# A change to a kernel

A Trainium2 kernel in Tile for eight cores. Each change is traced through the code before it is run; then its result is given, and at the end why.

## The inputs

From the reference program:

~~~python
kernel_name = 'mk_flamingo_gated_d2_seqx_r4_942aef'
~~~

The reference program's inputs, by name, type and shape, before any split over the cores:

~~~text
x: bfloat16 [64, 128, 256]
ctx_1024: bfloat16 [64, 128, 256]
g_xattn: bfloat16 [2]
g_ffn: bfloat16 [2]
L0_xattn_W_qkv: bfloat16 [256, 768]
L0_xattn_W_proj: bfloat16 [256, 256]
L0_xattn_b_proj: bfloat16 [256]
L0_ffn_router_w: bfloat16 [8, 256]
L0_ffn_w1: bfloat16 [8, 256, 1024]
L0_ffn_b1: bfloat16 [8, 1024]
L0_ffn_w2: bfloat16 [8, 1024, 256]
L0_ffn_b2: bfloat16 [8, 256]
L1_xattn_wq: bfloat16 [256, 256]
L1_xattn_wk: bfloat16 [256, 256]
L1_xattn_wv: bfloat16 [256, 256]
L1_xattn_wo: bfloat16 [256, 256]
L1_ffn_gate_W: bfloat16 [256, 4]
L1_ffn_gate_b: bfloat16 [4]
L1_ffn_W1: bfloat16 [4, 256, 256]
L1_ffn_b1: bfloat16 [4, 256]
L1_ffn_g1: bfloat16 [4, 256]
L1_ffn_be1: bfloat16 [4, 256]
L1_ffn_W2: bfloat16 [4, 256, 256]
L1_ffn_b2: bfloat16 [4, 256]
L1_ffn_g2: bfloat16 [4, 256]
L1_ffn_be2: bfloat16 [4, 256]
~~~

## The kernel

This version passes the check below.

~~~python
import numpy as np
from contextlib import ExitStack
from concourse import bass, mybir
BF = mybir.dt.bfloat16
HF = mybir.dt.float16
F32 = mybir.dt.float32
I32 = mybir.dt.int32
U32 = mybir.dt.uint32
ACT = mybir.ActivationFunctionType
OP = mybir.AluOpType
AX = mybir.AxisListType
ENG = mybir.EngineType
NB = 8
D = 256
H = 16
NE = 8
CAP = 1536.0
NX = 7
NT = NE + NX
NS = 5
FAST = True
def input_shard_spec():
    return {
        "x": (("core_a", "core_b", "hbm"), None, None),
        "ctx_1024": (("core_a", "core_b", "hbm"), None, None),
    }
def kernel(tc, ins, outs):
    nc = tc.nc
    out = outs[0][:, :, :]
    ins = {k: v[tuple(slice(None) for _ in v.shape)] for k, v in ins.items()}
    ctx = ExitStack()
    with ctx:
        _body(ctx, tc, nc, ins, out)
def _body(ctx, tc, nc, ins, out):
    V, S, G, T = nc.vector, nc.scalar, nc.gpsimd, nc.tensor
    cp = ctx.enter_context(tc.tile_pool(name="const", bufs=1))
    wk = ctx.enter_context(tc.tile_pool(name="work", bufs=2))
    w3 = ctx.enter_context(tc.tile_pool(name="work3", bufs=3))
    w1p = ctx.enter_context(tc.tile_pool(name="work1", bufs=1))
    sm = ctx.enter_context(tc.tile_pool(name="small", bufs=6))
    dr = ctx.enter_context(tc.tile_pool(name="dram", bufs=1, space=bass.MemoryType.DRAM))
    import ml_dtypes
    eye = np.eye(128, dtype=np.float32)
    cidb = nc.inline_tensor(eye.astype(ml_dtypes.bfloat16), name="c_identb")
    cidh = nc.inline_tensor(eye.astype(np.float16), name="c_identh")
    ctri = nc.inline_tensor(np.triu(np.ones((128, 128), np.float32), 1).astype(ml_dtypes.bfloat16), name="c_tri")
    clow = nc.inline_tensor(np.tril(np.ones((8, 8), np.float32), -1), name="c_low")
    ident = cp.tile([128, 128], BF, name="ident")
    identh = cp.tile([128, 128], HF, name="identh")
    tri = cp.tile([128, 128], BF, name="tri")
    cx = cp.tile([128, NB, D], BF, name="cx")
    xb = cp.tile([128, NB, D], BF, name="xb")
    wqkv = cp.tile([128, 2, 3 * D], BF, name="wqkv")
    cxr = ins["ctx_1024"].rearrange("b s d -> s b d")
    nc.sync.dma_start(out=ident[:], in_=cidb[:, :])
    nc.scalar.dma_start(out=xb[:], in_=ins["x"].rearrange("b s d -> s b d"))
    for i in range(2):
        nc.sync.dma_start(out=cx[:, 4 * i:4 * i + 4], in_=cxr[:, 4 * i:4 * i + 4])
    nc.sync.dma_start(out=wqkv[:], in_=ins["L0_xattn_W_qkv"].rearrange("(k p) n -> p k n", p=128))
    nc.scalar.dma_start(out=identh[:], in_=cidh[:, :])
    def load(shape, name, src, dt=BF, pool=cp):
        t = pool.tile(shape, dt, name=name)
        nc.sync.dma_start(out=t[:], in_=src)
        return t
    wp0 = load([128, 2, D], "wp0", ins["L0_xattn_W_proj"].rearrange("(k p) n -> p k n", p=128))
    gg = cp.tile([128, 4], BF, name="gg")
    nc.sync.dma_start(out=gg[:, 0:2], in_=ins["g_xattn"][None, :].to_broadcast([128, 2]))
    nc.sync.dma_start(out=gg[:, 2:4], in_=ins["g_ffn"][None, :].to_broadcast([128, 2]))
    def zrow(shape, name, rows_, src, pool=cp):
        t = pool.tile(shape, BF, name=name)
        V.memset(t[:], 0.0)
        nc.sync.dma_start(out=t[0:rows_, :], in_=src)
        return t
    brow = zrow([128, D], "brow", 1, ins["L0_xattn_b_proj"][None, :])
    rows = cp.tile([128, 128], BF, name="rows")
    V.memset(rows[:], 0.0)
    nc.sync.dma_start(out=rows[80:96, :], in_=ins["L0_ffn_router_w"].rearrange("e (m f) -> (e m) f", f=128))
    nc.sync.dma_start(out=rows[0:64, :], in_=ins["L0_ffn_b1"].rearrange("e (m f) -> (e m) f", f=128))
    nc.sync.dma_start(out=rows[64:72, :], in_=ins["L1_ffn_g1"].rearrange("e (m f) -> (e m) f", f=128))
    nc.sync.dma_start(out=rows[72:80, :], in_=ins["L1_ffn_be1"].rearrange("e (m f) -> (e m) f", f=128))
    nc.sync.dma_start(out=tri[:], in_=ctri[:, :])
    w4 = cp.tile([128, 4, 2, D], BF, name="w4")
    for i, n in enumerate(["wk", "wv", "wq", "wo"]):
        nc.sync.dma_start(out=w4[:, i], in_=ins["L1_xattn_" + n].rearrange("(k p) n -> p k n", p=128))
    pid = nc.sync.partition_id()
    lowm = cp.tile([128, 8], F32, name="lowm")
    nc.sync.dma_start(out=lowm[:], in_=clow[bass.ds(pid, 1), :].to_broadcast([128, 8]))
    ewx = ExitStack()
    ewp = ewx.enter_context(tc.tile_pool(name="expw", bufs=1))
    w1 = ewp.tile([128, NE, 2, 1024], BF, name="w1")
    w2 = ewp.tile([128, NE, 8, D], BF, name="w2")
    for e in range(NE):
        nc.sync.dma_start(out=w1[:, e], in_=ins["L0_ffn_w1"][e].rearrange("(k p) n -> p k n", p=128))
        nc.sync.dma_start(out=w2[:, e], in_=ins["L0_ffn_w2"][e].rearrange("(m p) n -> p m n", p=128))
    b2bc = load([128, NE * D], "b2bc", ins["L0_ffn_b2"].rearrange("(o e) f -> o (e f)", o=1).to_broadcast([128, NE * D]))
    gwt = load([128, 2, 4], "gwt", ins["L1_ffn_gate_W"].rearrange("(k p) n -> p k n", p=128))
    gbb = load([128, 4], "gbb", ins["L1_ffn_gate_b"][None, :].to_broadcast([128, 4]))
    xl_d = dr.tile([NB * 128, D], HF, name="xl_d")
    ys_d = dr.tile([NT * 128, D], HF, name="ys_d")
    ones = cp.tile([128, 128], BF, name="ones")
    V.memset(ones[:], 1.0)
    onesf = cp.tile([128, 1], F32, name="onesf")
    V.memset(onesf[:], 1.0)
    e0 = cp.tile([128, 128], HF, name="e0")
    V.memset(e0[:], 0.0)
    V.memset(e0[0:1, :], 1.0)
    nhalf = cp.tile([128, 8], F32, name="nhalf")
    V.memset(nhalf[:], -0.5)
    iot8 = cp.tile([128, 8], F32, name="iot8")
    G.iota(iot8[:], pattern=[[1, 8]], base=0, channel_multiplier=0, allow_small_or_imprecise_dtypes=True)
    iotl = cp.tile([128, 128], HF, name="iotl")
    G.iota(iotl[:], pattern=[[1, 128]], base=0, channel_multiplier=0, allow_small_or_imprecise_dtypes=True)
    iott = cp.tile([128, NT], F32, name="iott")
    G.iota(iott[:], pattern=[[1, NT]], base=0, channel_multiplier=0, allow_small_or_imprecise_dtypes=True)
    tokid = cp.tile([128, NB], F32, name="tokid")
    G.iota(tokid[:], pattern=[[128, NB]], base=0, channel_multiplier=1, allow_small_or_imprecise_dtypes=True)
    iotx = cp.tile([128, NX], F32, name="iotx")
    G.iota(iotx[:], pattern=[[1, NX]], base=0, channel_multiplier=0, allow_small_or_imprecise_dtypes=True)
    tg = cp.tile([128, 4], F32, name="tg")
    S.activation(tg[:], gg[:], ACT.Tanh)
    rTf = cp.tile([128, 128], F32, name="rTf")
    b1T, g1T, be1T = rTf[:, 0:64], rTf[:, 64:72], rTf[:, 72:80]
    rwT = cp.tile([128, 2, 8], BF, name="rwT")
    wpj = cp.tile([128, 2, 2, D], HF, name="wpj")
    brs = cp.tile([128, D], HF, name="brs")
    wq = cp.tile([128, 2, 2, 2, D], BF, name="wq")
    V.memset(wq[:, 0], 0.0)
    G.memset(wq[:, 1], 0.0)
    cxT = cp.tile([128, 2, NB * 128], HF, name="cxT")
    w4T = cp.tile([128, 4, 2, D], BF, name="w4T")
    kT = cp.tile([128, 2, 2, NB * 128], HF, name="kT")
    va = cp.tile([128, 2, NB, H, 17], HF, name="va")
    G.memset(va[:, :, :, :, 16:17], 1.0)
    X = cp.tile([128, NB, D], F32, name="X")
    Xs = [X]
    rds = cp.tile([128, 2, NB, H], F32, name="rds")
    xl = cp.tile([128, NB, D], HF, name="xl")
    L = cp.tile([128, NB, NE], F32, name="L")
    mx8 = cp.tile([128, NB, 8], F32, name="mx8")
    ix8 = cp.tile([128, NB, 8], U32, name="ix8")
    oh = cp.tile([128, NB, NE], BF, name="oh")
    ohs = cp.tile([128, NB + 1, NE], BF, name="ohs")
    V.memset(ohs[:, 0], 0.0)
    slf = cp.tile([128, NB], F32, name="slf")
    lof = cp.tile([128, NB], F32, name="lof")
    Am = cp.tile([128, NB, 128], HF, name="Am")
    def wq_prep(l, eng):
        for hf in range(2):
            for k in range(2):
                src = wqkv[:, k, 0:D] if l == 0 else w4T[:, 2, k]
                eng(wq[:, l, k, hf].rearrange("p (g c) -> p g c", c=32)[:, :, hf * 16:hf * 16 + 16],
                    src.rearrange("p (g c) -> p g c", c=32)[:, :, hf * 16:hf * 16 + 16])
    def k_prep(l, ps, g, c, eng):
        pk_ = ps.tile([128, 512], F32, name="pk", tag="kv")
        for k in range(2):
            lhs = wqkv[:, k, D + g * 128:D + (g + 1) * 128] if l == 0 else w4T[:, 0, k, g * 128:(g + 1) * 128]
            T.matmul(pk_[:], lhs, cxT[:, k, c * 512:(c + 1) * 512], start=(k == 0), stop=(k == 1))
        eng(kT[:, l, g, c * 512:(c + 1) * 512], pk_[:])
    def v_prep(l, ps, b, eng):
        pv = ps.tile([128, 2, D], F32, name="pv", tag="kv")
        for j in range(2):
            for k in range(2):
                rhs = wqkv[:, k, 2 * D:3 * D] if l == 0 else w4T[:, 1, k, :]
                T.matmul(pv[:, j], cxT[:, k, (b + j) * 128:(b + j + 1) * 128], rhs, start=(k == 0), stop=(k == 1))
        eng(va[:, l, b:b + 2, :, 0:16], pv[:].rearrange("p b (h d) -> p b h d", d=16))
    def tr2(ps, src, dst, eng):
        tp = ps.tile([128, 2, 128], HF, name="tp")
        for k in range(2):
            T.transpose(tp[:, k], src[:, k * 128:(k + 1) * 128], identh[:])
        eng(dst, tp[:])
    def rstd(rs, var):
        G.tensor_scalar_add(rs, var, 1e-5)
        G.tensor_tensor(rs, rs, nhalf[:, 0:rs.shape[-1]], OP.pow)
    def ln_stats(src_list, n):
        mv = sm.tile([128, n, 2], F32, name="mv%d" % n)
        for i, src in enumerate(src_list):
            st = sm.tile([128, 6], F32, name="st")
            V.bn_stats(st[:], src)
            V.bn_aggr(mv[:, i], st[:])
        rs = sm.tile([128, n], F32, name="rs%d" % n)
        rstd(rs[:], mv[:, :, 1])
        return mv, rs
    def a_xn(l, b, src, mv, rs):
        xn = wk.tile([128, D], HF, name="xn")
        V.tensor_scalar(xn[:], src, mv, rs, OP.subtract, OP.mult)
        return xn
    def a_xt(ps, xn):
        xnT = wk.tile([128, 2, 128], HF, name="xnT")
        tr2(ps, xn, xnT[:], V.tensor_copy)
        return xnT
    def a_q(l, ps, xnT):
        pq = ps.tile([128, 2, 2, 128], F32, name="pq")
        for hf in range(2):
            for g in range(2):
                for k in range(2):
                    T.matmul(pq[:, hf, g], wq[:, l, k, hf, g * 128:(g + 1) * 128], xnT[:, k], start=(k == 0), stop=(k == 1))
        qT = wk.tile([128, 2, 2, 128], HF, name="qT")
        S.copy(qT[:], pq[:])
        return qT
    def attn_q(l, ps, src, mv, rs):
        return a_q(l, ps, a_xt(ps, a_xn(l, 0, src, mv, rs)))
    def a_s(l, st_ps, b, qT, jp):
        bs = slice(b * 128, (b + 1) * 128)
        sps = st_ps.tile([128, 2, 2, 2, 128], F32, name="sps")
        for g in range(2):
            for jj in range(2):
                j = 2 * jp + jj
                r = slice(32 * j, 32 * j + 32)
                T.matmul(sps[:, jj, g], kT[r, l, g, bs], qT[r, :, g], start=True, stop=True)
        return sps
    def a_pv(ps, P, vb, rd):
        po = ps.tile([128, H, 17], F32, name="po")
        for j in range(4):
            for g in range(2):
                for hf in range(2):
                    h = g * 8 + j * 2 + hf
                    T.matmul(po[:, h], P[:, j, g, hf], vb[:, h], start=True, stop=True)
        V.reciprocal(rd, po[:, :, 16])
        on = wk.tile([128, H, 16], HF, name="on")
        V.tensor_tensor(on[:], po[:, :, 0:16], rd.unsqueeze(2).to_broadcast([128, H, 16]), OP.mult)
        return on
    def a_ot(ps, on):
        oT = wk.tile([128, 2, 128], HF, name="oT")
        tr2(ps, on[:].rearrange("p h d -> p (h d)"), oT[:], V.tensor_copy)
        return oT
    def a_py(l, ps, oT):
        py = ps.tile([128, D], F32, name="py")
        for k in range(2):
            T.matmul(py[:], oT[:, k], wpj[:, l, k], start=(k == 0), stop=(l == 1 and k == 1))
        if l == 0:
            T.matmul(py[:], e0[:], brs[:], start=False, stop=True)
        return py
    def attn_y(l, ps, on, src, dst):
        V.tensor_tensor(dst, a_py(l, ps, a_ot(ps, on))[:], src, OP.add)
    def attn_s_max(ps, st_ps, kb, qT):
        P = wk.tile([128, 4, 2, 2, 128], BF, name="P")
        for j in range(4):
            r = slice(32 * j, 32 * j + 32)
            sps = st_ps.tile([128, 2, 2, 128], F32, name="sps1")
            for g in range(2):
                for hf in range(2):
                    T.matmul(sps[:, g, hf], qT[r, hf, g], kb[r, g], start=True, stop=True)
            mx = sm.tile([128, 2, 2], F32, name="mx")
            V.tensor_reduce(mx[:], sps[:], AX.X, OP.max)
            sd = w1p.tile([128, 2, 2, 128], F32, name="sd")
            V.tensor_tensor(sd[:], sps[:], mx[:].unsqueeze(3).to_broadcast([128, 2, 2, 128]), OP.subtract)
            pr = w1p.tile([128, 2, 2, 128], BF, name="pr")
            S.activation(pr[:], sd[:], ACT.Exp, scale=0.25)
            for g in range(2):
                tp = ps.tile([128, 2, 128], BF, name="tpm")
                for hf in range(2):
                    T.transpose(tp[:, hf], pr[:, g, hf], ident[:])
                V.tensor_copy(P[:, j, g], tp[:])
        return P
    def attention_max(l, src):
        with ExitStack() as pp:
            ps = pp.enter_context(tc.tile_pool(name="psM%d" % l, bufs=1, space=bass.MemoryType.PSUM))
            st_ps = pp.enter_context(tc.tile_pool(name="psN%d" % l, bufs=2, space=bass.MemoryType.PSUM))
            flat = [t[:].rearrange("p b d -> p (b d)") for t in (src, Xs[l])]
            with tc.For_i(0, NB, 1) as b:
                xt = w1p.tile([128, D], F32, name="xt")
                kb = w1p.tile([128, 2, 128], HF, name="kb")
                vb = w1p.tile([128, H, 17], HF, name="vb")
                V.tensor_copy(xt[:], flat[0][:, bass.ds(b * 256, 256)])
                for g in range(2):
                    V.tensor_copy(kb[:, g], kT[:, l, g, bass.ds(b * 128, 128)])
                V.tensor_copy(vb[:].rearrange("p h d -> p (h d)"), va[:, l].rearrange("p b h d -> p (b h d)")[:, bass.ds(b * H * 17, H * 17)])
                mv, rs = ln_stats([xt[:]], 1)
                P = attn_s_max(ps, st_ps, kb, attn_q(l, ps, xt[:], mv[:, 0, 0:1], rs[:]))
                rd = sm.tile([128, H], F32, name="rd")
                yt = w1p.tile([128, D], F32, name="yt")
                attn_y(l, ps, a_pv(ps, P, vb, rd[:]), xt[:], yt[:])
                V.tensor_copy(flat[1][:, bass.ds(b * 256, 256)], yt[:])
    def unsafe_rows(l, ps):
        bad = cp.tile([128, NB * H], F32, name="bad%d" % l)
        nok = cp.tile([128, 1], F32, name="nok%d" % l)
        V.tensor_scalar(bad[:], rds[:, l].rearrange("p b h -> p (b h)"), 2.0 ** -100, None, OP.is_ge)
        V.scalar_tensor_tensor(bad[:], rds[:, l].rearrange("p b h -> p (b h)"), 2.0 ** 60, bad[:], OP.is_le, OP.mult, accum_out=nok[:])
        pn = ps.tile([1, 1], F32, name="pn", tag="py")
        T.matmul(pn[:], nok[:], onesf[:], start=True, stop=True)
        ni = cp.tile([1, 1], I32, name="ni%d" % l)
        V.tensor_scalar(ni[:], pn[:], -1.0, 128.0 * NB * H, OP.mult, OP.add)
        return ni
    def unsafe(ni):
        return nc.values_load(ni[0:1, 0:1], min_val=0, max_val=128 * NB * H) > 0
    pp = ExitStack()
    ps = pp.enter_context(tc.tile_pool(name="psA", bufs=2, space=bass.MemoryType.PSUM))
    for b in range(0, NB, 2):
        tp = ps.tile([128, 2, 256], BF, name="tpc")
        for j in range(2):
            for k in range(2):
                T.transpose(tp[:, k, j * 128:(j + 1) * 128], cx[:, b + j, k * 128:(k + 1) * 128], ident[:])
        (V.tensor_copy if b % 4 == 0 else S.copy)(cxT[:, :, b * 128:(b + 2) * 128], tp[:])
    wq_prep(0, V.tensor_copy)
    V.tensor_scalar_mul(wpj[:, 0], wp0[:], tg[:, 0:1])
    V.tensor_scalar_mul(brs[:], brow[:], tg[:, 0:1])
    mv0, rs0 = ln_stats([xb[:, b] for b in range(NB)], NB)
    for c in range(2):
        for g in range(2):
            k_prep(0, ps, g, c, V.tensor_copy if g == 0 else S.copy)
    for b in range(0, NB, 2):
        v_prep(0, ps, b, V.tensor_copy if b % 4 == 0 else S.copy)
    tp = ps.tile([128, 128], BF, name="tpr", tag="tpc")
    T.transpose(tp[:], rows[:], ident[:])
    V.tensor_copy(rTf[:], tp[:])
    V.tensor_copy(rwT[:], rTf[:, 80:96].rearrange("p (e m) -> p m e", m=2))
    pp.close()
    pp = ExitStack()
    ps = pp.enter_context(tc.tile_pool(name="psB", bufs=1, space=bass.MemoryType.PSUM, reuse_waits="tile"))
    st_ps = pp.enter_context(tc.tile_pool(name="psS", bufs=2, space=bass.MemoryType.PSUM, reuse_waits="tile"))
    class Router:
        def __init__(self):
            self.s, self.n, self.x, self.p = {}, {}, {}, {}
        def src(self, b):
            return X[:, b]
        def dst(self, b):
            return xl[:, b]
        def stat(self, b):
            self.s[b] = ln_stats([self.src(b)], 1)
        def nbias(self, b):
            mv, rs = self.s[b]
            self.n[b] = sm.tile([128, 1], F32, name="nb")
            V.scalar_tensor_tensor(self.n[b][:], mv[:, 0, 0:1], -1.0, rs[:], OP.mult, OP.mult)
        def norm(self, b):
            S.activation(self.dst(b), self.src(b), ACT.Identity, bias=self.n.pop(b)[:], scale=self.s.pop(b)[1][:])
            nc.sync.dma_start(out=xl_d[b * 128:(b + 1) * 128, :], in_=xl[:, b])
        def trans(self, b, ps):
            self.x[b] = wk.tile([128, 2, 128], HF, name="xlT")
            tr2(ps, xl[:, b], self.x[b][:], V.tensor_copy)
        def lin(self, b, ps):
            xlT = self.x.pop(b)
            pl = self.p[b] = ps.tile([128, NE], F32, name="pl", tag="py")
            for k in range(2):
                T.matmul(pl[:], xlT[:, k], rwT[:, k], start=(k == 0), stop=(k == 1))
            V.tensor_copy(L[:, b], pl[:])
        def arg(self, b):
            V.max(mx8[:, b], L[:, b])
            V.max_index(ix8[:, b], mx8[:, b], L[:, b])
            V.tensor_scalar(oh[:, b], iot8[:], ix8[:, b, 0:1], None, OP.is_equal)
        def pos(self, b, ps):
            pr = ps.tile([128, NE], F32, name="pr", tag="py")
            T.matmul(pr[:], tri[:], oh[:, b], start=True, stop=False)
            T.matmul(pr[:], ones[:], ohs[:, b], start=False, stop=True)
            V.tensor_tensor(ohs[:, b + 1], ohs[:, b], oh[:, b], OP.add)
            jk = sm.tile([128, NE], F32, name="jk")
            V.scalar_tensor_tensor(jk[:], pr[:], 1.0, oh[:, b], OP.mult, OP.mult, accum_out=slf[:, b:b + 1])
        def extra(self, b, ps):
            pass
        def all(self, ps):
            for b in range(NB):
                self.stat(b), self.nbias(b), self.norm(b), self.trans(b, ps), self.lin(b, ps), self.arg(b), self.pos(b, ps)
    def pipeline(l, srcs, prep, stats, R):
        xs_, xts, qs, s0, Ps, ons, ots, ms = {}, {}, {}, {}, {}, {}, {}, {}
        ok = lambda b: 0 <= b < NB
        flag = None
        def expo(b, jp, sps):
            if jp == 0:
                Ps[b] = wk.tile([128, 4, 2, 2, 128], BF, name="P")
            S.activation(Ps[b][:, 2 * jp:2 * jp + 2], sps[:], ACT.Exp, scale=0.25)
        with tc.manual_schedule(engines={ENG.PE, ENG.Activation, ENG.DVE}):
            for i in range(-4, NB + 4):
                if ok(i + 1):
                    expo(i + 1, 0, s0.pop(i + 1))
                    expo(i + 1, 1, a_s(l, st_ps, i + 1, qs.pop(i + 1), 1))
                if ok(i - 3):
                    R.pos(i - 3, ps)
                if ok(i - 1):
                    R.stat(i - 1)
                if ok(i + 2):
                    xts[i + 2] = a_xt(ps, xs_.pop(i + 2))
                if ok(i):
                    ons[i] = a_pv(ps, Ps.pop(i), va[:, l, i], rds[:, l, i])
                if ok(i - 1):
                    R.nbias(i - 1)
                if ok(i + 2):
                    qs[i + 2] = a_q(l, ps, xts.pop(i + 2))
                if ok(i - 2):
                    R.trans(i - 2, ps)
                if ok(i):
                    ots[i] = a_ot(ps, ons.pop(i))
                if ok(i - 1):
                    R.norm(i - 1)
                if ok(i - 2):
                    R.lin(i - 2, ps)
                if i == NB - 1:
                    flag = unsafe_rows(l, ps)
                R.extra(i, ps)
                if ok(i):
                    py = a_py(l, ps, ots.pop(i))
                if ok(i + 3):
                    xs_[i + 3] = a_xn(l, i + 3, srcs[:, i + 3], *ms.pop(i + 3))
                if ok(i):
                    V.tensor_tensor(Xs[l][:, i], py[:], srcs[:, i], OP.add)
                if ok(i + 2):
                    s0[i + 2] = a_s(l, st_ps, i + 2, qs[i + 2], 0)
                if ok(i - 2):
                    R.arg(i - 2)
                if ok(i + 4):
                    prep(i + 4)
                    ms[i + 4] = stats(i + 4)
        return flag
    router = Router()
    flag = pipeline(0, xb, lambda b: None, lambda b: (mv0[:, b, 0:1], rs0[:, b:b + 1]), router)
    pp.close()
    with tc.If(unsafe(flag), preferred_fallthrough_block=False):
        attention_max(0, xb)
        with tc.tile_pool(name="psR", bufs=2, space=bass.MemoryType.PSUM) as ps:
            router.all(ps)
    pp = ExitStack()
    ps = pp.enter_context(tc.tile_pool(name="psC", bufs=1, space=bass.MemoryType.PSUM, reuse_waits="tile"))
    lii = cp.tile([128, NB], I32, name="lii")
    V.tensor_copy(lii[:], slf[:])
    V.tensor_single_scalar(lii[:], lii[:], 127, op=OP.bitwise_and)
    V.tensor_copy(lof[:], lii[:])
    pc = ps.tile([128, NE], F32, name="pc")
    T.matmul(pc[:], ones[:], ohs[:, NB], start=True, stop=True)
    cnt = cp.tile([128, NE], F32, name="cnt")
    V.tensor_copy(cnt[:], pc[:])
    nt = cp.tile([128, NE], F32, name="nt")
    ti = cp.tile([128, NE], I32, name="ti")
    V.tensor_scalar(ti[:], cnt[:], 127.0, None, OP.add)
    V.tensor_single_scalar(ti[:], ti[:], 7, op=OP.arith_shift_right)
    V.tensor_scalar(nt[:], ti[:], -1.0, 0.0, OP.add, OP.max)
    ends = cp.tile([128, NE], F32, name="ends")
    z8 = cp.tile([128, NE], F32, name="z8")
    V.memset(z8[:], 0.0)
    V.tensor_tensor_scan(ends[:], nt[:], z8[:], 0.0, OP.add, OP.add)
    nx = cp.tile([128, 1], I32, name="nx")
    V.tensor_copy(nx[:], ends[:, NE - 1:NE])
    exf = cp.tile([128, NB], F32, name="exf")
    V.tensor_copy(exf[:], ix8[:, :, 0])
    xb2 = cp.tile([128, 2, NE], F32, name="xb2")
    V.tensor_tensor(xb2[:, 0], ends[:], nt[:], OP.subtract)
    sel = cp.tile([128, 2, NB, NE], F32, name="sel")
    sl2 = cp.tile([128, 2, NB], F32, name="sl2")
    V.tensor_tensor(sel[:, 0], oh[:], xb2[:, 0].unsqueeze(1).to_broadcast([128, NB, NE]), OP.mult)
    V.tensor_reduce(sl2[:, 0], sel[:, 0], AX.X, OP.add)
    q7 = cp.tile([128, NB], F32, name="q7")
    hi = cp.tile([128, NB], F32, name="hi")
    V.tensor_tensor(q7[:], slf[:], lof[:], OP.subtract)
    V.tensor_scalar(q7[:], q7[:], 1.0 / 128, None, OP.mult)
    V.tensor_tensor(hi[:], sl2[:, 0], exf[:], OP.subtract)
    V.scalar_tensor_tensor(hi[:], hi[:], NE - 1.0, q7[:], OP.add, OP.add)
    V.scalar_tensor_tensor(hi[:], q7[:], 1.0, hi[:], OP.is_ge, OP.mult)
    V.tensor_tensor(hi[:], hi[:], exf[:], OP.add)
    for b in range(NB):
        V.tensor_scalar(Am[:, b], iotl[:], lof[:, b:b + 1], None, OP.is_equal)
    Bm = cp.tile([128, NB, NT], HF, name="Bm")
    V.tensor_tensor(Bm[:], hi[:].unsqueeze(2).to_broadcast([128, NB, NT]), iott[:].unsqueeze(1).to_broadcast([128, NB, NT]), OP.is_equal)
    V.tensor_tensor(Bm[:], Bm[:], tokid[:].unsqueeze(2).to_broadcast([128, NB, NT]), OP.mult)
    pi = ps.tile([128, NT], F32, name="pi")
    for b in range(NB):
        T.matmul(pi[:], Am[:, b], Bm[:, b], start=(b == 0), stop=(b == NB - 1))
    srcix = cp.tile([128, NT], U32, name="srcix")
    V.tensor_copy(srcix[:], pi[:])
    cmp_ = cp.tile([128, NX, NE], F32, name="cmp")
    V.tensor_tensor(cmp_[:], ends[:].unsqueeze(1).to_broadcast([128, NX, NE]), iotx[:].unsqueeze(2).to_broadcast([128, NX, NE]), OP.is_le)
    ef = cp.tile([128, NX], F32, name="ef")
    V.tensor_reduce(ef[:], cmp_[:], AX.X, OP.add)
    ei = cp.tile([128, NX], I32, name="ei")
    V.tensor_scalar(ei[:], ef[:], 7.0, None, OP.min)
    every = cp.tile([128, 8, NE], F32, name="every")
    with tc.collective(replica_groups=[list(range(8))], shared_outs=[every[:]], sems=1) as cc:
        (recv,) = cc.sems
        inc = cc.remote_dma_broadcast_einops(every[:], cnt[:], remote_sem=recv, repeat="R p f -> S p R f")
        cc.wait_inc(recv, 16, acquire=[every[:]])
    gix = cp.tile([128, NB], U32, name="gix")
    prb = cp.tile([128, NB], F32, name="prb")
    def late_routing():
        V.scalar_tensor_tensor(gix[:], hi[:], 128.0, lof[:], OP.mult, OP.add)
        eo = cp.tile([128, NE, 8], F32, name="eo")
        V.tensor_tensor(eo[:], every[:].rearrange("p r e -> p e r"), lowm[:].unsqueeze(1).to_broadcast([128, NE, 8]), OP.mult)
        V.tensor_reduce(xb2[:, 1], eo[:], AX.X, OP.add)
        V.tensor_tensor(sel[:, 1], oh[:], xb2[:, 1].unsqueeze(1).to_broadcast([128, NB, NE]), OP.mult)
        V.tensor_reduce(sl2[:, 1], sel[:, 1], AX.X, OP.add)
        le = cp.tile([128, NB, NE], F32, name="le")
        V.tensor_tensor(le[:], L[:], mx8[:, :, 0:1].to_broadcast([128, NB, NE]), OP.subtract)
        S.activation(le[:], le[:], ACT.Exp)
        V.tensor_reduce(prb[:], le[:], AX.X, OP.add)
        V.reciprocal(prb[:], prb[:])
        V.tensor_scalar_mul(prb[:], prb[:], tg[:, 2:3])
        V.tensor_tensor(sl2[:, 1], sl2[:, 1], slf[:], OP.add)
        V.scalar_tensor_tensor(prb[:], sl2[:, 1], CAP, prb[:], OP.is_lt, OP.mult)
    pp.close()
    wm1, wm2 = [t[:].rearrange("p (k e) n -> p k e n", k=2) for t in (xb, cx)]
    for k in range(2):
        nc.sync.dma_start(out=wm1[:, k], in_=ins["L1_ffn_W1"][:, k * 128:(k + 1) * 128, :].rearrange("e p n -> p e n"))
        nc.sync.dma_start(out=wm2[:, k], in_=ins["L1_ffn_W2"][:, k * 128:(k + 1) * 128, :].rearrange("e p n -> p e n"))
    b12 = cp.tile([128, 2, D], BF, name="b12")
    b12c = cp.tile([128, 2, D], HF, name="b12c")
    V.memset(b12[:], 0.0)
    for k in range(2):
        nc.sync.dma_start(out=b12[0:4, k], in_=ins["L1_ffn_b%d" % (k + 1)])
    w1c = xl[:].rearrange("p (k e) n -> p k e n", k=2)
    w2c = cp.tile([128, 2, 4, D], HF, name="w2c")
    def centre(dst, src, n, name):
        sr = cp.tile([128, n], F32, name=name)
        V.tensor_reduce(sr[:], src, AX.X, OP.add)
        V.tensor_scalar(sr[:], sr[:], 1.0 / D, None, OP.mult)
        for i in range(n):
            V.tensor_scalar(dst[:, i], src[:, i], sr[:, i:i + 1], None, OP.subtract)
    def prep_experts(i):
        if i < 4:
            k = i % 2
            centre(*((w1c[:, k], wm1[:, k]) if i < 2 else (w2c[:, k], wm2[:, k])), 4, "sw%d" % i)
        elif i == 4:
            centre(b12c[:], b12[:], 2, "sb12")
    pp = ExitStack()
    ps = pp.enter_context(tc.tile_pool(name="psD", bufs=2, space=bass.MemoryType.PSUM, reuse_waits="tile"))
    w1e = w1[:].rearrange("p e k n -> p (e k n)")
    w2e = w2[:].rearrange("p e m n -> p (e m n)")
    ereg, xss, phs, hts = {}, {}, {}, {}
    def f_load(t):
        xs = w3.tile([128, D], HF, name="xs")
        G.indirect_dma_start(out=xs[:], out_offset=None, in_=xl_d[:, :],
                             in_offset=bass.IndirectOffsetOnAxis(ap=srcix[:, t:t + 1], axis=0))
        xss[t] = xs
    def f_up(t):
        e = ereg[t] = t if t < NE else nc.values_load(ei[0:1, t - NE:t - NE + 1], engines=[ENG.PE, ENG.DVE], min_val=0, max_val=NE - 1)
        xsT = wk.tile([128, 2, 128], HF, name="xsT")
        tr2(ps, xss.pop(t), xsT[:], V.tensor_copy)
        ph = ps.tile([128, 8, 128], F32, name="ph")
        for m in range(8):
            for k in range(2):
                T.matmul(ph[:, m], w1e[:, bass.ds(e * 2048 + (k * 1024 + m * 128), 128)], xsT[:, k], start=(k == 0), stop=(k == 1))
        phs[t] = ph
    def f_gelu(t):
        e = ereg[t]
        hb = wk.tile([128, 8, 128], HF, name="hb")
        V.tensor_tensor(hb[:], phs.pop(t)[:], b1T[:, bass.ds(e * 8, 8)].unsqueeze(2).to_broadcast([128, 8, 128]), OP.add)
        ht = wk.tile([128, 8, 128], HF, name="ht")
        S.activation(ht[:], hb[:], ACT.Gelu)
        hts[t] = ht
    def f_down(t):
        e = ereg.pop(t)
        ht = hts.pop(t)
        py = ps.tile([128, D], F32, name="py2")
        for m in range(8):
            T.matmul(py[:], ht[:, m], w2e[:, bass.ds(e * 2048 + m * 256, 256)], start=(m == 0), stop=(m == 7))
        ys = wk.tile([128, D], HF, name="ys")
        V.tensor_tensor(ys[:], py[:], b2bc[:, bass.ds(e * 256, 256)], OP.add)
        nc.sync.dma_start(out=ys_d[t * 128:(t + 1) * 128, :], in_=ys[:])
    stages = ((4, f_load), (2, f_up), (1, f_gelu), (0, f_down))
    def run(order, hook=None):
        n = len(order)
        for i in range(-4, n):
            if hook and i == 3:
                hook()
            for d, f in stages:
                if 0 <= i + d < n:
                    f(order[i + d])
    with tc.If(nc.values_load(nx[0:1, 0:1], min_val=0, max_val=NX) > NS, preferred_fallthrough_block=False):
        run(list(range(NE + NS, NT)))
    run(list(range(NE + NS)), late_routing)
    for i in range(5):
        prep_experts(i)
    pp.close()
    yg = cp.tile([128, NB, D], HF, name="yg")
    for b in range(NB):
        G.indirect_dma_start(out=yg[:, b], out_offset=None, in_=ys_d[:, :],
                             in_offset=bass.IndirectOffsetOnAxis(ap=gix[:, b:b + 1], axis=0))
    pp = ExitStack()
    ps = pp.enter_context(tc.tile_pool(name="psK", bufs=3, space=bass.MemoryType.PSUM, reuse_waits="tile"))
    for i in range(4):
        tp = ps.tile([128, 2, 256], BF, name="tpw", tag="kv")
        for k in range(2):
            for j in range(2):
                T.transpose(tp[:, k, j * 128:(j + 1) * 128], w4[:, i, j, k * 128:(k + 1) * 128], ident[:])
        (V.tensor_copy if i % 2 else S.copy)(w4T[:, i], tp[:])
    V.tensor_scalar_mul(wpj[:, 1], w4T[:, 3], tg[:, 1:2])
    wq_prep(1, S.copy)
    for c in range(2):
        for g in range(2):
            k_prep(1, ps, g, c, V.tensor_copy if g else S.copy)
    for b in range(0, NB, 2):
        v_prep(1, ps, b, V.tensor_copy if b % 4 else S.copy)
    pp.close()
    ewx.close()
    gat = ctx.enter_context(tc.tile_pool(name="gat", bufs=1))
    X1 = gat.tile([128, NB, D], F32, name="X1")
    Xs.append(X1)
    g2bc = load([128, 4 * D], "g2bc", ins["L1_ffn_g2"].rearrange("(o e) f -> o (e f)", o=1).to_broadcast([128, 4 * D]), pool=gat)
    be2x = gat.tile([128, NB, D], BF, name="be2x")
    V.memset(be2x[:], 0.0)
    for b in range(NB):
        nc.sync.dma_start(out=be2x[4 * b:4 * b + 4, b], in_=ins["L1_ffn_be2"])
    pp = ExitStack()
    ps = pp.enter_context(tc.tile_pool(name="psE", bufs=1, space=bass.MemoryType.PSUM, reuse_waits="tile"))
    st_ps = pp.enter_context(tc.tile_pool(name="psF", bufs=2, space=bass.MemoryType.PSUM, reuse_waits="tile"))
    def add_experts(b):
        V.scalar_tensor_tensor(X[:, b], yg[:, b], prb[:, b:b + 1], X[:, b], OP.mult, OP.add)
    def stats1(b):
        mv, rs = ln_stats([X[:, b]], 1)
        return mv[:, 0, 0:1], rs[:]
    c2 = gat.tile([128, 4, D], HF, name="c2")
    V.memset(c2[:], 0.0)
    be1h = gat.tile([128, 8], HF, name="be1h")
    nbe1 = gat.tile([128, 8], F32, name="nbe1")
    V.tensor_copy(be1h[:], be1T)
    V.tensor_scalar(nbe1[:], be1T, -1.0, None, OP.mult)
    sel = gat.tile([128, 4, 256], HF, name="sel")
    V.tensor_copy(sel[:], identh[:, 0:4].unsqueeze(2).to_broadcast([128, 4, 256]))
    x3s = gat.tile([128, NB, D], HF, name="x3s")
    x3T = gat.tile([128, NB // 2, 2, 256], HF, name="x3T")
    gp8 = gat.tile([128, NB, 8], F32, name="gp8")
    G.memset(gp8[:], -1e30)
    m8s = gat.tile([128, NB, 8], F32, name="m8s")
    i8s = gat.tile([128, NB, 8], U32, name="i8s")
    class Gate(Router):
        def src(self, b):
            return X1[:, b]
        def norm(self, b):
            S.activation(x3s[:, b], X1[:, b], ACT.Identity, bias=self.n.pop(b)[:], scale=self.s.pop(b)[1][:])
        def trans(self, b, ps):
            self.x[b] = x3T[:, b // 2, :, (b % 2) * 128:(b % 2) * 128 + 128]
            tr2(ps, x3s[:, b], self.x[b], V.tensor_copy)
        def lin(self, b, ps):
            xt = self.x.pop(b)
            pg = ps.tile([128, 4], F32, name="pg", tag="py")
            for k in range(2):
                T.matmul(pg[:], xt[:, k], gwt[:, k], start=(k == 0), stop=(k == 1))
            V.tensor_tensor(gp8[:, b, 0:4], pg[:], gbb[:], OP.add)
        def arg(self, b):
            V.max(m8s[:, b], gp8[:, b])
            V.max_index(i8s[:, b], m8s[:, b], gp8[:, b])
        def pos(self, b, ps):
            pass
        def extra(self, b, ps):
            if 0 <= b < 4:
                pc2 = ps.tile([1, D], F32, name="pc2", tag="py")
                for k in range(2):
                    T.matmul(pc2[:], be1h[:, b * 2 + k:b * 2 + k + 1], w2c[:, k, b], start=(k == 0), stop=False)
                T.matmul(pc2[:], identh[:, b:b + 1], b12c[:, 1], start=False, stop=True)
                S.copy(c2[0:1, b], pc2[:])
    gate = Gate()
    flag = pipeline(1, X, add_experts, stats1, gate)
    pp.close()
    with tc.If(unsafe(flag), preferred_fallthrough_block=False):
        attention_max(1, X)
        with tc.tile_pool(name="psT", bufs=2, space=bass.MemoryType.PSUM) as ps:
            gate.all(ps)
    wts = gat.tile([128, NB, 4], F32, name="wts")
    wpad = gat.tile([128, 128], HF, name="wpad")
    wT = gat.tile([128, 128], HF, name="wT")
    G.memset(wpad[:], 0.0)
    def gates(ps):
        ex = gat.tile([128, 2, NB], F32, name="ex")
        i2 = gat.tile([128, NB, 2], F32, name="i2")
        V.tensor_copy(i2[:], i8s[:, :, 0:2])
        V.tensor_tensor(ex[:, 0], m8s[:, :, 1], m8s[:, :, 0], OP.subtract)
        S.activation(ex[:, 0], ex[:, 0], ACT.Exp)
        V.tensor_scalar(ex[:, 1], ex[:, 0], 1.0, None, OP.add)
        V.reciprocal(ex[:, 1], ex[:, 1])
        V.tensor_scalar(ex[:, 1], ex[:, 1], tg[:, 3:4], None, OP.mult)
        V.tensor_tensor(ex[:, 0], ex[:, 0], ex[:, 1], OP.mult)
        wt2 = gat.tile([128, NB, 4], F32, name="wt2")
        for t, c in ((wts, 0), (wt2, 1)):
            V.tensor_tensor(t[:], iot8[:, 0:4].unsqueeze(1).to_broadcast([128, NB, 4]), i2[:, :, c:c + 1].to_broadcast([128, NB, 4]), OP.is_equal)
            V.tensor_tensor(t[:], t[:], ex[:, 1 - c].unsqueeze(2).to_broadcast([128, NB, 4]), OP.mult)
        V.tensor_tensor(wts[:], wts[:], wt2[:], OP.add)
        V.tensor_copy(wpad[:, 0:32], wts[:].rearrange("p b e -> p (b e)"))
        wTp = ps.tile([128, 128], HF, name="wTp", tag="v")
        T.transpose(wTp[:], wpad[:], identh[:])
        V.tensor_copy(wT[:], wTp[:])
    evp = ctx.enter_context(tc.tile_pool(name="evp", bufs=1))
    pp = ExitStack()
    psh = pp.enter_context(tc.tile_pool(name="psG", bufs=3, space=bass.MemoryType.PSUM, reuse_waits="tile"))
    ps1 = pp.enter_context(tc.tile_pool(name="psV", bufs=1, space=bass.MemoryType.PSUM, reuse_waits="tile"))
    ps2 = pp.enter_context(tc.tile_pool(name="psH", bufs=2, space=bass.MemoryType.PSUM, reuse_waits="tile"))
    NP = NB // 2
    NU = NP * 4
    hs, sqs, vs, sds, nbs, us, ts, p2s, v2s, accs = ({} for _ in range(10))
    def s_up(u):
        p, e = divmod(u, 4)
        h = psh.tile([128, 2, 256], F32, name="h")
        for m in range(2):
            for k in range(2):
                T.matmul(h[:, m], w1c[:, k, e, m * 128:(m + 1) * 128], x3T[:, p, k], start=(k == 0), stop=False)
            T.matmul(h[:, m], b12c[:, 0, m * 128:(m + 1) * 128], sel[:, e], start=False, stop=True)
        hs[u] = h
    def s_sq(u):
        sq = w3.tile([128, 2, 256], BF, name="sq")
        S.activation(sq[:], hs[u][:], ACT.Square)
        sqs[u] = sq
    def s_var(u):
        sq = sqs.pop(u)
        v = ps1.tile([128, 260], F32, name="v")
        for m in range(2):
            T.matmul(v[:, 0:256], inv[:], sq[:, m], start=(m == 0), stop=(m == 1))
        for i in range(2):
            for m in range(2):
                T.matmul(v[:, 256 + i:257 + i], sq[:, m, i * 128:(i + 1) * 128], inv[:, 0:1], start=(m == 0), stop=(m == 1))
        vs[u] = v
    def s_sd(u):
        v = vs.pop(u)
        sd = w4p.tile([128, 256], HF, name="sd1")
        S.activation(sd[:], v[:, 0:256], ACT.Sqrt, bias=eps[:])
        t = sm.tile([128, 2], F32, name="t")
        V.tensor_scalar(t[:], v[:, 256:258], 1e-5, 1e-10, OP.mult, OP.add)
        sds[u], ts[u] = sd, t
    def s_nb(u):
        e = u % 4
        nb = w3.tile([128, 2, 256], HF, name="nbx")
        for m in range(2):
            (G if m else V).tensor_scalar(nb[:, m], sds[u][:], nbe1[:, e * 2 + m:e * 2 + m + 1], None, OP.mult)
        nbs[u] = nb
    def s_relu(u):
        e = u % 4
        h, nb = hs.pop(u), nbs.pop(u)
        ut = w3.tile([128, 2, 256], HF, name="ut")
        for m in range(2):
            V.scalar_tensor_tensor(ut[:, m], h[:, m], g1T[:, e * 2 + m:e * 2 + m + 1], nb[:, m], OP.mult, OP.max)
        us[u] = ut
    def s_down(u):
        e = u % 4
        ut, sd = us.pop(u), sds.pop(u)
        p2 = ps2.tile([128, 2, D], F32, name="p2")
        for i in range(2):
            c = slice(i * 128, (i + 1) * 128)
            for k in range(2):
                T.matmul(p2[:, i], ut[:, k, c], w2c[:, k, e], start=(k == 0), stop=False)
            T.matmul(p2[:, i], sd[:, c], c2[:, e], start=False, stop=True)
        p2s[u] = p2
    def s_var2(u):
        v2 = sm.tile([128, 2], F32, name="v2")
        for i in range(2):
            jk = wk.tile([128, D], BF, name="jk2")
            S.activation(jk[:], p2s[u][:, i], ACT.Square, scale=1.0 / 16, accum_out=v2[:, i:i + 1])
        G.tensor_tensor(v2[:], v2[:], ts.pop(u)[:], OP.add)
        S.activation(v2[:], v2[:], ACT.Sqrt)
        v2s[u] = v2
    def s_out(u):
        p, e = divmod(u, 4)
        p2 = p2s.pop(u)
        sc = v2s.pop(u)
        V.reciprocal(sc[:], sc[:])
        V.tensor_tensor(sc[:], sc[:], wts[:, 2 * p:2 * p + 2, e], OP.mult)
        zz = wk.tile([128, 2, D], HF, name="zz")
        for i in range(2):
            V.scalar_tensor_tensor(zz[:, i], p2[:, i], sc[:, i:i + 1], g2bc[:, e * 256:(e + 1) * 256], OP.mult, OP.mult)
        us[u] = zz
    def s_acc(u):
        p, e = divmod(u, 4)
        if e == 0:
            accs[p] = ps2.tile([128, 2, D], F32, name="acc")
            T.matmul(accs[p][:], dtg[:], x3s[:, 2 * p:2 * p + 2], start=True, stop=False)
            for i in range(2):
                T.matmul(accs[p][:, i], wT[:], be2x[:, 2 * p + i], start=False, stop=False)
        T.matmul(accs[p][:], identh[:], us.pop(u)[:], start=False, stop=(e == 3))
    w4p = ctx.enter_context(tc.tile_pool(name="work4", bufs=4))
    dtg = gat.tile([128, 128], HF, name="dtg")
    V.tensor_scalar_mul(dtg[:], identh[:], tg[:, 3:4])
    inv = gat.tile([128, 128], BF, name="inv")
    V.memset(inv[:], 1.0 / D)
    eps = gat.tile([128, 1], F32, name="eps")
    V.memset(eps[:], 1e-5)
    o3 = out.rearrange("(r b) s d -> s r b d", r=8)
    evs = [evp.tile([128, 8, 2, D], BF, name="ev%d" % p) for p in range(NP)]
    with tc.collective(replica_groups=[list(range(8))], shared_outs=[t[:] for t in evs], sems=NP) as cc:
        sems = cc.sems
        def fetch(p):
            cc.wait_inc(sems[p], 16, acquire=[evs[p][:]])
            for r in range(8):
                (nc.sync if r % 2 else nc.scalar).dma_start(out=o3[:, r, 2 * p:2 * p + 2], in_=evs[p][:, r])
        def g_out(p):
            fin = w3.tile([128, 2, D], BF, name="fin")
            V.tensor_tensor(fin[:], accs.pop(p)[:], X1[:, 2 * p:2 * p + 2], OP.add)
            cc.remote_dma_broadcast_einops(evs[p][:], fin[:], remote_sem=sems[p], repeat="R p b f -> S p R b f")
            if p > 0:
                fetch(p - 1)
        gates(ps1)
        order = ((1, s_down), (0, s_out), (4, s_up), (4, s_sq), (3, s_var), (2, s_relu), (3, s_sd), (3, s_nb), (1, s_var2), (0, s_acc))
        for i in range(-4, NU):
            for d, f in order:
                if 0 <= i + d < NU:
                    f(i + d)
            if i >= 0 and i % 4 == 3:
                g_out(i // 4)
        fetch(NP - 1)
    pp.close()
~~~

## The check

Each version is built for the chip and then run in the instruction-level simulator with its race detector on. The run must end, and the outputs must be finite and agree with the reference within bounds. A version can fail by a data race, a semaphore race, a deadlock, NaN or inf, wrong values, a read of memory that it has not written, or a refusal by the build. The simulator fills memory that was never written with NaN and refuses most reads of bytes that still belong to an earlier tile. Tile gives a tile its slot at its first write; tiles of one tag take their slots in the order in which the code first writes them, while other ready work may be reordered; a deadlock over slots is found when the kernel is built.

## Change 1, to the kernel above

~~~diff
--- before.py
+++ after.py
@@ -208,13 +208,15 @@
                 r = slice(32 * j, 32 * j + 32)
                 T.matmul(sps[:, jj, g], kT[r, l, g, bs], qT[r, :, g], start=True, stop=True)
         return sps
-    def a_pv(ps, P, vb, rd):
+    def a_pv(ps, P, vb):
         po = ps.tile([128, H, 17], F32, name="po")
         for j in range(4):
             for g in range(2):
                 for hf in range(2):
                     h = g * 8 + j * 2 + hf
                     T.matmul(po[:, h], P[:, j, g, hf], vb[:, h], start=True, stop=True)
+        return po
+    def a_on(po, rd):
         V.reciprocal(rd, po[:, :, 16])
         on = wk.tile([128, H, 16], HF, name="on")
         V.tensor_tensor(on[:], po[:, :, 0:16], rd.unsqueeze(2).to_broadcast([128, H, 16]), OP.mult)
@@ -223,15 +225,17 @@
         oT = wk.tile([128, 2, 128], HF, name="oT")
         tr2(ps, on[:].rearrange("p h d -> p (h d)"), oT[:], V.tensor_copy)
         return oT
-    def a_py(l, ps, oT):
-        py = ps.tile([128, D], F32, name="py")
+    def a_py(l, py, oT):
         for k in range(2):
-            T.matmul(py[:], oT[:, k], wpj[:, l, k], start=(k == 0), stop=(l == 1 and k == 1))
+            T.matmul(py, oT[:, k], wpj[:, l, k], start=(k == 0), stop=(l == 1 and k == 1))
         if l == 0:
-            T.matmul(py[:], e0[:], brs[:], start=False, stop=True)
-        return py
+            T.matmul(py, e0[:], brs[:], start=False, stop=True)
+    def p_tile(ps):
+        return ps.tile([128, 273], F32, name="py")
     def attn_y(l, ps, on, src, dst):
-        V.tensor_tensor(dst, a_py(l, ps, a_ot(ps, on))[:], src, OP.add)
+        py = p_tile(ps)
+        a_py(l, py[:, 0:256], a_ot(ps, on))
+        V.tensor_tensor(dst, py[:, 0:256], src, OP.add)
     def attn_s_max(ps, st_ps, kb, qT):
         P = wk.tile([128, 4, 2, 2, 128], BF, name="P")
         for j in range(4):
@@ -269,17 +273,17 @@
                 P = attn_s_max(ps, st_ps, kb, attn_q(l, ps, xt[:], mv[:, 0, 0:1], rs[:]))
                 rd = sm.tile([128, H], F32, name="rd")
                 yt = w1p.tile([128, D], F32, name="yt")
-                attn_y(l, ps, a_pv(ps, P, vb, rd[:]), xt[:], yt[:])
+                attn_y(l, ps, a_on(a_pv(ps, P, vb), rd[:]), xt[:], yt[:])
                 V.tensor_copy(flat[1][:, bass.ds(b * 256, 256)], yt[:])
-    def unsafe_rows(l, ps):
+    def unsafe_rows(l, py):
         bad = cp.tile([128, NB * H], F32, name="bad%d" % l)
         nok = cp.tile([128, 1], F32, name="nok%d" % l)
         V.tensor_scalar(bad[:], rds[:, l].rearrange("p b h -> p (b h)"), 2.0 ** -100, None, OP.is_ge)
         V.scalar_tensor_tensor(bad[:], rds[:, l].rearrange("p b h -> p (b h)"), 2.0 ** 60, bad[:], OP.is_le, OP.mult, accum_out=nok[:])
-        pn = ps.tile([1, 1], F32, name="pn", tag="py")
-        T.matmul(pn[:], nok[:], onesf[:], start=True, stop=True)
+        pn = py[0:1, 272:273]
+        T.matmul(pn, nok[:], onesf[:], start=True, stop=True)
         ni = cp.tile([1, 1], I32, name="ni%d" % l)
-        V.tensor_scalar(ni[:], pn[:], -1.0, 128.0 * NB * H, OP.mult, OP.add)
+        V.tensor_scalar(ni[:], pn, -1.0, 128.0 * NB * H, OP.mult, OP.add)
         return ni
     def unsafe(ni):
         return nc.values_load(ni[0:1, 0:1], min_val=0, max_val=128 * NB * H) > 0
@@ -327,28 +331,36 @@
         def trans(self, b, ps):
             self.x[b] = wk.tile([128, 2, 128], HF, name="xlT")
             tr2(ps, xl[:, b], self.x[b][:], V.tensor_copy)
-        def lin(self, b, ps):
+        def lin(self, b, py):
             xlT = self.x.pop(b)
-            pl = self.p[b] = ps.tile([128, NE], F32, name="pl", tag="py")
             for k in range(2):
-                T.matmul(pl[:], xlT[:, k], rwT[:, k], start=(k == 0), stop=(k == 1))
-            V.tensor_copy(L[:, b], pl[:])
-        def arg(self, b):
-            V.max(mx8[:, b], L[:, b])
-            V.max_index(ix8[:, b], mx8[:, b], L[:, b])
-            V.tensor_scalar(oh[:, b], iot8[:], ix8[:, b, 0:1], None, OP.is_equal)
-        def pos(self, b, ps):
-            pr = ps.tile([128, NE], F32, name="pr", tag="py")
-            T.matmul(pr[:], tri[:], oh[:, b], start=True, stop=False)
-            T.matmul(pr[:], ones[:], ohs[:, b], start=False, stop=True)
+                T.matmul(py[:, 256:264], xlT[:, k], rwT[:, k], start=(k == 0), stop=(k == 1))
+            V.tensor_copy(L[:, b], py[:, 256:264])
+        def arg(self, b, k):
+            if k == 0:
+                V.max(mx8[:, b], L[:, b])
+            elif k == 1:
+                V.max_index(ix8[:, b], mx8[:, b], L[:, b])
+            else:
+                V.tensor_scalar(oh[:, b], iot8[:], ix8[:, b, 0:1], None, OP.is_equal)
+        def pos(self, b, py):
+            pr = py[:, 264:272]
+            T.matmul(pr, tri[:], oh[:, b], start=True, stop=False)
+            T.matmul(pr, ones[:], ohs[:, b], start=False, stop=True)
             V.tensor_tensor(ohs[:, b + 1], ohs[:, b], oh[:, b], OP.add)
             jk = sm.tile([128, NE], F32, name="jk")
-            V.scalar_tensor_tensor(jk[:], pr[:], 1.0, oh[:, b], OP.mult, OP.mult, accum_out=slf[:, b:b + 1])
+            V.scalar_tensor_tensor(jk[:], pr, 1.0, oh[:, b], OP.mult, OP.mult, accum_out=slf[:, b:b + 1])
         def extra(self, b, ps):
             pass
         def all(self, ps):
             for b in range(NB):
-                self.stat(b), self.nbias(b), self.norm(b), self.trans(b, ps), self.lin(b, ps), self.arg(b), self.pos(b, ps)
+                py = p_tile(ps)
+                self.stat(b), self.nbias(b), self.norm(b), self.trans(b, ps), self.lin(b, py)
+                for k in range(3):
+                    self.arg(b, k)
+                self.pos(b, py)
+    def keep_warm(py):
+        T.matmul(py[:, 0:256], ident[:], cxT[:, 0, 0:256], start=True, stop=True)
     def pipeline(l, srcs, prep, stats, R):
         xs_, xts, qs, s0, Ps, ons, ots, ms = {}, {}, {}, {}, {}, {}, {}, {}
         ok = lambda b: 0 <= b < NB
@@ -359,42 +371,54 @@
             S.activation(Ps[b][:, 2 * jp:2 * jp + 2], sps[:], ACT.Exp, scale=0.25)
         with tc.manual_schedule(engines={ENG.PE, ENG.Activation, ENG.DVE}):
             for i in range(-4, NB + 4):
+                py = p_tile(ps)
                 if ok(i + 1):
-                    expo(i + 1, 0, s0.pop(i + 1))
-                    expo(i + 1, 1, a_s(l, st_ps, i + 1, qs.pop(i + 1), 1))
-                if ok(i - 3):
-                    R.pos(i - 3, ps)
+                    for jp in range(2):
+                        expo(i + 1, jp, s0.pop((i + 1, jp)))
+                if ok(i + 2):
+                    xts[i + 2] = a_xt(ps, xs_.pop(i + 2))
+                if ok(i):
+                    po = a_pv(ps, Ps.pop(i), va[:, l, i])
                 if ok(i - 1):
                     R.stat(i - 1)
                 if ok(i + 2):
-                    xts[i + 2] = a_xt(ps, xs_.pop(i + 2))
+                    qs[i + 2] = a_q(l, ps, xts.pop(i + 2))
                 if ok(i):
-                    ons[i] = a_pv(ps, Ps.pop(i), va[:, l, i], rds[:, l, i])
+                    ons[i] = a_on(po, rds[:, l, i])
+                if ok(i - 2):
+                    R.trans(i - 2, ps)
+                if -2 <= i < NB:
+                    keep_warm(py)
+                if ok(i):
+                    ots[i] = a_ot(ps, ons.pop(i))
+                if ok(i - 2):
+                    R.lin(i - 2, py)
                 if ok(i - 1):
                     R.nbias(i - 1)
-                if ok(i + 2):
-                    qs[i + 2] = a_q(l, ps, xts.pop(i + 2))
-                if ok(i - 2):
-                    R.trans(i - 2, ps)
-                if ok(i):
-                    ots[i] = a_ot(ps, ons.pop(i))
-                if ok(i - 1):
                     R.norm(i - 1)
                 if ok(i - 2):
-                    R.lin(i - 2, ps)
+                    R.arg(i - 2, 0)
+                if ok(i - 3):
+                    R.pos(i - 3, py)
                 if i == NB - 1:
-                    flag = unsafe_rows(l, ps)
+                    flag = unsafe_rows(l, py)
                 R.extra(i, ps)
+                if -2 <= i < NB:
+                    keep_warm(py)
                 if ok(i):
-                    py = a_py(l, ps, ots.pop(i))
+                    a_py(l, py[:, 0:256], ots.pop(i))
                 if ok(i + 3):
                     xs_[i + 3] = a_xn(l, i + 3, srcs[:, i + 3], *ms.pop(i + 3))
+                if ok(i - 2):
+                    R.arg(i - 2, 1)
                 if ok(i):
-                    V.tensor_tensor(Xs[l][:, i], py[:], srcs[:, i], OP.add)
+                    V.tensor_tensor(Xs[l][:, i], py[:, 0:256], srcs[:, i], OP.add)
                 if ok(i + 2):
-                    s0[i + 2] = a_s(l, st_ps, i + 2, qs[i + 2], 0)
+                    qT = qs.pop(i + 2)
+                    for jp in range(2):
+                        s0[i + 2, jp] = a_s(l, st_ps, i + 2, qT, jp)
                 if ok(i - 2):
-                    R.arg(i - 2)
+                    R.arg(i - 2, 2)
                 if ok(i + 4):
                     prep(i + 4)
                     ms[i + 4] = stats(i + 4)
@@ -614,20 +638,21 @@
         def trans(self, b, ps):
             self.x[b] = x3T[:, b // 2, :, (b % 2) * 128:(b % 2) * 128 + 128]
             tr2(ps, x3s[:, b], self.x[b], V.tensor_copy)
-        def lin(self, b, ps):
+        def lin(self, b, py):
             xt = self.x.pop(b)
-            pg = ps.tile([128, 4], F32, name="pg", tag="py")
             for k in range(2):
-                T.matmul(pg[:], xt[:, k], gwt[:, k], start=(k == 0), stop=(k == 1))
-            V.tensor_tensor(gp8[:, b, 0:4], pg[:], gbb[:], OP.add)
-        def arg(self, b):
-            V.max(m8s[:, b], gp8[:, b])
-            V.max_index(i8s[:, b], m8s[:, b], gp8[:, b])
+                T.matmul(py[:, 256:260], xt[:, k], gwt[:, k], start=(k == 0), stop=(k == 1))
+            V.tensor_tensor(gp8[:, b, 0:4], py[:, 256:260], gbb[:], OP.add)
+        def arg(self, b, k):
+            if k == 0:
+                V.max(m8s[:, b], gp8[:, b])
+            elif k == 1:
+                V.max_index(i8s[:, b], m8s[:, b], gp8[:, b])
         def pos(self, b, ps):
             pass
         def extra(self, b, ps):
             if 0 <= b < 4:
-                pc2 = ps.tile([1, D], F32, name="pc2", tag="py")
+                pc2 = ps.tile([1, D], F32, name="pc2", tag="tp")
                 for k in range(2):
                     T.matmul(pc2[:], be1h[:, b * 2 + k:b * 2 + k + 1], w2c[:, k, b], start=(k == 0), stop=False)
                 T.matmul(pc2[:], identh[:, b:b + 1], b12c[:, 1], start=False, stop=True)
~~~

### Trace

1. The diff, hunk by hunk.
   - `a_pv` now ends after its matmuls and returns `po`; `a_on` does the reciprocal into `rd` and the multiply into `on`.
   - `a_py` writes a caller's access pattern. `p_tile` makes `[128, 273]` F32 under tag `py`; `attn_y` uses columns 0:256.
   - `attention_max` calls `a_on(a_pv(ps, P, vb), rd[:])`.
   - `unsafe_rows` writes `py[0:1, 272:273]`.
   - `lin` writes columns 256:264, `pos` columns 264:272; `arg` is split in three; `all` makes one `py` per block.
   - `keep_warm` is a new matmul into `py[:, 0:256]`.
   - `pipeline` is reordered: one `py` per trip, both halves of `a_s` issued a trip earlier, `pos` after `lin`.
   - `Gate.lin` and `Gate.arg` follow suit; `pc2` moves from tag `py` to tag `tp`.

2. PSUM space. `py` takes 273*4 = 1092 bytes, one bank. psB holds `tp`, `pq` (2048 bytes), `po` (1088 bytes) and `py`, one slot each: 4 banks. psS holds `sps`, 4096 bytes in two slots: 4 banks. The total is 8 of 8. psE and psF come to the same, since `pc2` (1024 bytes) shares `tp`'s bank. psM needs `tp`, `pq`, `tpm`, `po`, `py`, 5 banks, plus 2 for `sps1`. psR and psT need 4. Each pool set fits.

3. Splitting `a_pv`. In trip i, `po = a_pv(...)` is followed by stat and `a_q`, then `ons[i] = a_on(po, rds[:, l, i])`. Does `po` get reused in between? The only other writer is the next trip's `a_pv`, and its slot wait is on `a_on`'s reads, earlier on VectorE. `po` is bound under `ok(i)`, as is its use. `on` is then read by `a_ot` in the same trip. Both callers have the new signature.

4. Could the groups in `py`'s bank destroy one another's sums? PE order in a middle trip, i = 4: `keep_warm` (0:256), `lin(2)` (256:264), `pos(1)` (264:272), `keep_warm` again, `a_py` (0:256). The Trainium skill's PSUM page says that a `first_mm` clears the written-bits of the whole bank over the quadrants it touches, but not the data. The danger is an open group. `lin` issues k = 0 and k = 1 before `pos` starts; `pos` issues its two before the next start; `a_py` issues k = 0, k = 1 and, for l = 0, the `e0` term without another `py` matmul between. No start falls inside an open group, so finished columns keep their numbers.

5. The last full trip, i = 7, adds `T.matmul(pn, nok[:], onesf[:], start=True, stop=True)` at partition 0, column 272. It is a closed group of one matmul, and only ni's `tensor_scalar` reads it. `rds` for b = 7 was written by `a_on` earlier in the trip, so all eight blocks exist. The later `keep_warm` and `a_py` write only columns 0:256.

6. Can PE write this bank while VectorE reads another column? `V.tensor_copy(L[:, b], py[:, 256:264])` is followed on PE by `pos`, and `jk`'s read of `pr` by `keep_warm`. The same skill page calls disjoint columns in one bank and quadrant a collision. Here all are slices of one tile, and Tile's bank tracker serializes two engines on the same bank within a tensor, so each PE write waits for the earlier VectorE read. The cost is time, not order.

7. Do those waits close a cycle under `manual_schedule`? Every dependency points to an instruction earlier in the code, and each of PE, ACT and VectorE keeps code order. `pos(i-3)` needs `oh`, written by `arg(i-3, 2)` at the end of the previous trip. `arg(i-2, 0)` follows `lin(i-2)`; parts 1 and 2 follow in turn. `nbias(i-1)` needs GpSimd's `rs`, whose input came from `R.stat` earlier. No instruction waits on a later one.

8. `sps` slots. Trip -2: `a_s(0,0)` and `a_s(0,1)` take both slots. Trip -1: two `expo(0, .)` read them, then `a_s(1, .)` refills both after those reads. Trip 6 reads block 7, and `ok(8)` is false, so nothing is left. Two tiles live with two slots. Within a tile `jj` steps 2*2*128*4 = 2048 bytes, so each row tile j has its own bank. `qT` is popped in the trip that makes it. `P`: `expo(i+1)` writes one buffer while block i holds the other, and block i-1 was read a trip ago.

9. `py` slots. One slot, one tile per trip. The first write is `keep_warm` from trip -2 through 7, `lin` in 8 and 9, `pos` in 10 for l = 0. The preceding tile's last reader is the residual add or an earlier read, always before in code. On trips -2 and -1 the tile is written and never read, so only PE accesses precede its release. Trips -4, -3 and 11, with 10 for the gate, make a tile that is never written; a slot is taken at first write, so these take none. The printed lines show no other rule for them.

10. `keep_warm`'s operands: `ident` is `[128, 128]` bf16, `cxT[:, 0, 0:256]` is `[128, 256]` fp16, and the output is 256 fp32 columns within one bank. Both are 16-bit, as in the existing `wq` with `xnT` products. `cxT` was filled by the psA loop and lives in `cp` through layer 1. Its result cannot leak: `a_py` begins with `start=(k == 0)` and overwrites columns 0:256.

11. `tp` sharing. Order per trip: `a_xt`, `R.trans`, `a_ot`, then `pc2` for b = 0..3. Each is emptied by a copy issued before the next write; `S.copy(c2[0:1, b], pc2[:])` empties the last. `w2c` and `b12c` were prepared before. This closes without a held slot.

12. Fallback. `Router.all` makes `py` per block, calls `lin`, three `arg` parts, `pos`; the gate ignores part 2 and `pos`. Operand shapes match the old `pl`, `pr` and `pg`, and every column read has just been written.

13. Weighing. The riskiest new access is VectorE reading one column group while PE writes another in the shared `py` bank; the one-tile tracking of step 6 and the closed groups of step 4 answer it. The remaining doubt is the never-written tiles of step 9. The forecast is a pass.

Verdict before the run: it passes the check (chance of passing: 86 in 100).

### Result

The version passed the check.

## Why change 1 passed

A near version deadlocked:

~~~text
concourse.bass_interp.DeadlockException: Deadlock detected!
Tile py_1012 (needed by I-1013, InstMatmult from kernel.py::284) is waiting for a slot of tag 'py' (without tag= or offset=, a tile's tag is its name) of pool 'psB' (bufs=1); all of that tag's slots are held by py_956.
If the tiles on a line above must be live at the same time, raise bufs= for their tag or give some of them another tag.
Core 0, ins I-1015, InstTensorScalarPtr from kernel.py::286 deadlocked waiting for instruction I-1013, InstMatmult from kernel.py::284 to complete in instruction I-1015
[cut]
~~~

From that version to this one:

~~~diff
--- before.py
+++ after.py
@@ -232,5 +232,5 @@
             T.matmul(py, e0[:], brs[:], start=False, stop=True)
     def p_tile(ps):
-        return ps.tile([128, 272], F32, name="py")
+        return ps.tile([128, 273], F32, name="py")
     def attn_y(l, ps, on, src, dst):
         py = p_tile(ps)
@@ -276,13 +276,13 @@
                 attn_y(l, ps, a_on(a_pv(ps, P, vb), rd[:]), xt[:], yt[:])
                 V.tensor_copy(flat[1][:, bass.ds(b * 256, 256)], yt[:])
-    def unsafe_rows(l, ps):
+    def unsafe_rows(l, py):
         bad = cp.tile([128, NB * H], F32, name="bad%d" % l)
         nok = cp.tile([128, 1], F32, name="nok%d" % l)
         V.tensor_scalar(bad[:], rds[:, l].rearrange("p b h -> p (b h)"), 2.0 ** -100, None, OP.is_ge)
         V.scalar_tensor_tensor(bad[:], rds[:, l].rearrange("p b h -> p (b h)"), 2.0 ** 60, bad[:], OP.is_le, OP.mult, accum_out=nok[:])
-        pn = p_tile(ps)
-        T.matmul(pn[0:1, 0:1], nok[:], onesf[:], start=True, stop=True)
+        pn = py[0:1, 272:273]
+        T.matmul(pn, nok[:], onesf[:], start=True, stop=True)
         ni = cp.tile([1, 1], I32, name="ni%d" % l)
-        V.tensor_scalar(ni[:], pn[0:1, 0:1], -1.0, 128.0 * NB * H, OP.mult, OP.add)
+        V.tensor_scalar(ni[:], pn, -1.0, 128.0 * NB * H, OP.mult, OP.add)
         return ni
     def unsafe(ni):
@@ -402,5 +402,5 @@
                     R.pos(i - 3, py)
                 if i == NB - 1:
-                    flag = unsafe_rows(l, ps)
+                    flag = unsafe_rows(l, py)
                 R.extra(i, ps)
                 if -2 <= i < NB:
~~~

The place most easily broken is the single `py` slot of psB and psE. After this change one `py` tile lives through a whole trip of `pipeline`, from its first `keep_warm` to the residual add, so any second tile of tag `py` first written between those two cannot get a slot.

The near version had such a tile. In its `unsafe_rows`, `pn = p_tile(ps)` was written by `T.matmul(pn[0:1, 0:1], nok[:], onesf[:], ...)` at i = NB - 1, while the trip's own `py` was still to be used by `keep_warm`, `a_py` and the add. The message fits: `py_1012`, needed by matmul I-1013, waits on tag 'py' of 'psB' (bufs=1), held by `py_956`; I-1015, a tensor_scalar a little further on and likely the one that makes `ni`, waits for it. The order of PE and VectorE is fixed by `tc.manual_schedule`, so the later uses could not go first.

The passing version takes no second tile: `pn = py[0:1, 272:273]`, with `p_tile` widened to 273 columns. For the gate, `pc2` uses tag "tp", whose tiles are each emptied before the next. The rule comes from the message: live tiles of one tag need as many slots.

On a chip. No chip run of this version is shown, and a pass in the simulator leaves that open.

The trace in hindsight. The forecast was right. Steps 5, 9 and 11 decide it together: `pn` is a slice, one `py` tile per trip, `pc2` under `tp`. None says outright that a second `py` tile inside a trip would deadlock, so the central risk is closed by count and not named; step 13 ranks the bank sharing of step 6 as riskiest instead.

Step 9 recounts correctly: `Gate.lin` last runs for block 7 at i = 9 and `Gate.pos` does nothing, so trip 10 of the gate writes no `py`, while for l = 0 `pos` writes it there. Step 1's "both halves of `a_s` issued a trip earlier" holds only as a trip before their exponentials: against the old code half 0 stays in its trip and only half 1 moved. No step that the verdict rests on is false.

The result settles step 9's doubt about never-written tiles. Step 2's banks recount to 8 of 8.

To carry over. When a change makes one tile of a bufs=1 tag live across a whole loop trip, list every other tile of that tag first written inside the trip, including those in helpers that run on one trip only, and check that each became a slice or took another tag, or that bufs= was raised for the tag.
